# A change to a kernel

A Trainium2 kernel in raw Bass. Each change is traced through the code before it is run; then its result is given, and at the end why.

## The inputs

From the reference program:

~~~python
kernel_name = 'mk_macaron_d1_jaxref_r8_f244ec'
_drawn_inputs = setup_inputs
def setup_inputs(seed: int=0):
    np.random.seed(seed)
    _w = jnp.asarray
    def _L0_attn_setup():
        import jax, jax.numpy as jnp
        import numpy as np
        B, T, D, P, ALPHA, PR = (4, 512, 128, 64, 4, 64)
        key = jax.random.key(seed)
        ks = jax.random.split(key, 9)
        g = lambda k, shape, scale: jax.random.normal(k, shape, jnp.float32) * scale
        return {'x': jax.random.normal(ks[0], (B, T, D), jnp.float32), 'W_toP': g(ks[1], (D, P), D ** (-0.5)), 'W_U': g(ks[2], (D, P, ALPHA), D ** (-0.5)), 'W_F': g(ks[3], (D, P), D ** (-0.5)), 'W_V': g(ks[4], (P, ALPHA), 1.0), 'W_lam': g(ks[5], (P, PR), P ** (-0.5)), 'B_mat': g(ks[6], (P, PR), P ** (-0.5)), 'C_mat': g(ks[7], (PR, P), PR ** (-0.5)), 'W_fromP': g(ks[8], (P, D), P ** (-0.5))}
    _L0_attn_in = _L0_attn_setup()
    def _L0_ffn_setup():
        import jax, jax.numpy as jnp
        import numpy as np
        HIDDEN = 128
        NUM_EXPERTS = 8
        TOP_K = 2
        B, S = (2, 256)
        key = jax.random.key(seed)
        k1, k2, k3, k4, k5 = jax.random.split(key, 5)
        d, dff, E = (HIDDEN, 4 * HIDDEN, NUM_EXPERTS)
        x = jax.random.normal(k1, (B, S, d), dtype=jnp.float32)
        W1 = jax.random.normal(k2, (E, d, dff), dtype=jnp.float32) * (1.0 / np.sqrt(d))
        b1 = jax.random.normal(k3, (E, dff), dtype=jnp.float32) * 0.01
        W2 = jax.random.normal(k4, (E, dff, d), dtype=jnp.float32) * (1.0 / np.sqrt(dff))
        b2 = jax.random.normal(k5, (E, d), dtype=jnp.float32) * 0.01
        return {'x': x, 'W1': W1, 'b1': b1, 'W2': W2, 'b2': b2}
    _L0_ffn_in = _L0_ffn_setup()
    _d = {'L0_attn_x': _L0_attn_in['x'], 'L0_attn_W_toP': _L0_attn_in['W_toP'], 'L0_attn_W_U': _L0_attn_in['W_U'], 'L0_attn_W_F': _L0_attn_in['W_F'], 'L0_attn_W_V': _L0_attn_in['W_V'], 'L0_attn_W_lam': _L0_attn_in['W_lam'], 'L0_attn_B_mat': _L0_attn_in['B_mat'], 'L0_attn_C_mat': _L0_attn_in['C_mat'], 'L0_attn_W_fromP': _L0_attn_in['W_fromP'], 'L0_ffn_W1': _L0_ffn_in['W1'], 'L0_ffn_b1': _L0_ffn_in['b1'], 'L0_ffn_W2': _L0_ffn_in['W2'], 'L0_ffn_b2': _L0_ffn_in['b2']}
    _x0 = _d['L0_attn_x']
    _d['L0_attn_x'] = jax.random.normal(jax.random.fold_in(jax.random.key(seed), 1), (16, 512, 128), dtype=_x0.dtype)
    del _x0
    return _d
def setup_inputs(seed=0):
    import zlib
    import numpy as np
    out = dict(_drawn_inputs(seed))
    spreads = {}
    factors = {'L0_ffn_b1': 8.0, 'L0_ffn_b2': 8.0}
    for name, (base, spread) in spreads.items():
        noise = np.random.default_rng([zlib.crc32(name.encode()), seed]).standard_normal(out[name].shape)
        drawn = base * np.exp(spread * noise) if base else spread * noise
        out[name] = jnp.asarray(drawn.astype(out[name].dtype))
    for name, factor in factors.items():
        out[name] = (out[name] * factor).astype(out[name].dtype)
    return out
~~~

## The kernel

This version passes the check below. Parts that the changes do not touch are left out, as marked.

~~~python
from contextlib import ExitStack
import concourse.bass as bass
from concourse import mybir
F32, F16, I32 = mybir.dt.float32, mybir.dt.float16, mybir.dt.int32
ALU = mybir.AluOpType
ACT = mybir.ActivationFunctionType
AX = mybir.AxisListType
PE_E, ACT_E, DVE_E = mybir.EngineType.PE, mybir.EngineType.Activation, mybir.EngineType.DVE
P = 128
EPS = 1e-5
def macaron_kernel(nc, x, W_toP, W_U, W_F, W_V, W_lam, B_mat, C_mat, W_fromP, W1, b1, W2, b2, out):
    B, T, D = x.shape
    E, _, DFF = W1.shape
    R = W_lam.shape[1]
    NA = W_U.shape[2]
    N = B * T
    NT = N // P
    FT = 256
    SUB = FT // P
    NJ = N // FT + E - 1
    NB = NJ * SUB
    CH = DFF // P
    RW = D + 2
    SLOTS = 4
    LOOPED = (NJ - SLOTS - 3) // SLOTS * SLOTS
    AHEAD, BEHIND = 3, 2
    XC = 8
    NX = NT // XC
    NPAIR = B // 2
    GRP = 16
    WS = CH * 2 * P
    assert D == P and T == 4 * P and N // 2 >= 2048 and NJ % 2 == 1 and XC * P == 2 * T
    x_t = x.rearrange("b (t p) d -> p (b t) d", p=P)
    with ExitStack() as ctx:
        def sb(name, shape, dt=F32):
            return ctx.enter_context(nc.sbuf_tensor(name, shape, dt))
        def sem(name):
            return ctx.enter_context(nc.semaphore(name))
# ... lines 39 to 42 left out
        ps = ctx.enter_context(nc.psum_tensor("ps", [P, 8, 512], F32))
        H = [ps[:, 2 * e:2 * e + 2, :].rearrange("p a (b n) -> p (a b) n", n=FT) for e in range(2)]
        Y = [ps[:, 4 + k, :].rearrange("p (s n) -> p s n", s=SUB) for k in range(2)]
        XTP = ps[:, 6, 0:FT]
        X = sb("X", [P, NT, RW])
        bn = sb("bn", [P, NT, 6])
        w1s = sb("w1s", [P, E, WS], F16)
        w2s = sb("w2s", [P, E, CH, 2 * P], F16)
        w1r = sb("w1r", [P, E, DFF])
        w2r = sb("w2r", [P, E, CH, D])
        b1r = sb("b1r", [E * CH, P])
# ... lines 54 to 67 stand in the diff
        upper16 = sb("upper16", [P, P], F16)
# ... lines 69 to 75 stand in the diff
        jstart_i = sb("jstart_i", [P, NJ + 1], I32)
        jstart = sb("jstart", [P, NJ + 1])
        cls_s = sb("cls_s", [P, NT])
# ... lines 79 to 86 left out
        n8 = sb("n8", [P, E])
        n8_i = sb("n8_i", [P, E], I32)
# ... lines 89 to 95 stand in the diff
        b_i = sb("b_i", [P, NT], I32)
        gm = sb("gm", [P, NT // GRP, NB])
        g_f = sb("g_f", [P, NB])
# ... lines 99 to 108 left out
        l_a = sb("l_a", [P, NT])
        l_b = sb("l_b", [P, NT])
        l_c = sb("l_c", [P, NT])
# ... lines 112 to 118 stand in the diff
        xlo = [sb(f"xlo{k}", [P, FT], F16) for k in range(2)]
        h32 = [sb(f"h32_{e}", [P, CH, FT]) for e in range(2)]
        hhi = [[sb(f"hhi{k}{e}", [P, CH, FT], F16) for e in range(2)] for k in range(2)]
        hlo = [[sb(f"hlo{k}{e}", [P, CH, FT], F16) for e in range(2)] for k in range(2)]
        O = [sb(f"O{k}", [P, SUB, D]) for k in range(SLOTS)]
        wtop = sb("wtop", [P, R])
        wu = sb("wu", [P, R, NA])
        wv = sb("wv", [P, R, NA])
        wt = sb("wt", [P, R])
        wtT = sb("wtT", [R, P])
        wf = sb("wf", [P, R])
        bm = sb("bm", [R, R])
        cm = sb("cm", [R, R])
        cT2 = sb("cT2", [R, 2 * R])
        wfp = sb("wfp", [R, D])
        wA = sb("wA", [P, 2 * R])
        wB = sb("wB", [P, 2 * R])
        wL = sb("wL", [P, P])
        m1 = sb("m1", [P, D])
        m2 = [sb(f"m2{h}", [P, D]) for h in range(2)]
        pool1 = w1r[:].rearrange("p e f -> p (e f)")
        pool2 = w2r[:].rearrange("p e c d -> p (e c d)")
        XN = [pool2[:, k * XC * D:(k + 1) * XC * D].rearrange("p (t d) -> p t d", d=D) for k in range(2)]
        XT = [pool2[:, (2 + k) * XC * D:(3 + k) * XC * D].rearrange("p (h t) -> p h t", h=2) for k in range(2)]
        FG = pool1[:, 0:T]
        UU, LAM, SS = ([pool1[:, (1 + 2 * i + k) * T:(2 + 2 * i + k) * T] for k in range(2)] for i in range(3))
        x_in = [sem(f"x_in{c}") for c in range(NX)]
        x1_in = [sem(f"x1_in{c}") for c in range(NX)]
        w_in = [sem(f"w_in{i}") for i in range(4)]
        a_in = sem("a_in")
        zero_row = sem("zero_row")
        rows_out = [sem("rows_out0"), sem("rows_out1")]
# ... lines 151 to 167 stand in the diff
        pool_past = sem("pool_past")
        gath = [sem(f"gath{k}") for k in range(SLOTS)]
# ... lines 170 to 178 left out
        res_done = sem("res_done")
        y_ready = sem("y_ready")
# ... lines 181 to 187 stand in the diff
        mu = sem("mu")
        mfg = sem("mfg")
# ... lines 190 to 232 left out
        def table(engine, tab, width, top, back=0):
            held = {}
            def load(off, t, n):
# ... lines 236 to 238 left out
                _, vals = nc.values_load_multi_w_load_instructions(
                    tab[0:1, bass.ds(t * (SLOTS * width) + tiles[0] * width, len(tiles) * width)], engines=[engine],
                    min_val=0, max_val=top,
                    skip_runtime_bounds_check_because="the table is worked out from classes clamped to 0 .. E - 1")
                for i, m in enumerate(tiles):
                    held[m] = vals[i * width:(i + 1) * width]
# ... lines 245 to 275 stand in the diff
            for k in range(SLOTS):
                sp.wait_ge(scat[k], 16 * SUB * of_slot(k))
# ... lines 278 to 284 stand in the diff
            for k in range(SLOTS):
                sp.wait_ge(scat[k], 2 * 16 * SUB * of_slot(k))
        @block.gpsimd
        def _(pool):
            nc.gpsimd.iota(iota_i[:], [[1, P]], base=0, channel_multiplier=0)
            nc.gpsimd.iota(tokid_i[:], [[0, NT // GRP], [P, GRP]], base=1, channel_multiplier=1)
            nc.gpsimd.iota(jstart_i[:], [[FT, NJ + 1]], base=0, channel_multiplier=0).then_inc(const_pool, 1)
            pool.wait_ge(const_dve, 2)
            nc.gpsimd.affine_select(out=ident[:], in_=ident[:], compare_op=ALU.is_equal, fill=0.0, base=0,
# ... lines 294 to 300 stand in the diff
                        nc.gpsimd.indirect_dma_start(
                            out=G[tile.slot][:, s, :], out_offset=None, in_=rows,
# ... lines 303 to 309 left out
                def step(tile, loop=False):
                    if tile.off == -1:
                        pool.wait_ge(route_ready, 1 + r)
                        pool.wait_ge(rows_out[r], 32 if r == 0 else 16 * (NPAIR // 2))
# ... lines 314 to 331 left out
                        scatter(tile + -BEHIND, idx)
# ... lines 333 to 352 stand in the diff
                    act.wait_ge(h_ready[e], tile.done())
                    if tile.off >= 1:
                        act.wait_ge(lo_done[e], (tile + -1).done())
                    bias = b1t[:, bass.ds(held[tile.off][e], CH)]
                    for c in range(CH):
                        ins = nc.scalar.activation(h32[e][:, c, :], H[e][:, c, :], ACT.Relu,
                                                   bias=bias[:, c:c + 1])
                    ins.then_inc(relu_done[e], 1)
                def step(tile, loop=False):
                    if has(tile, loop, 0):
                        relu(tile, 0)
                    if has(tile, loop, 1):
# ... lines 365 to 368 left out
                        nc.scalar.activation(xhi[nxt.k][:], XTP, ACT.Copy).then_inc(xhi_ready, 1)
                    if has(tile, loop, 0):
# ... lines 371 to 374 left out
                        nc.scalar.activation(hhi[tile.k][1][:], h32[1][:], ACT.Copy).then_inc(hi_act, 1)
# ... lines 376 to 398 stand in the diff
                    act.wait_ge(mlam, q)
                nc.scalar.activation(FG[R:2 * R, :], ps[R:2 * R, 2, :], ACT.Sigmoid)
                nc.scalar.activation(FG[0:R, :], ps[0:R, 3, :], ACT.Sigmoid).then_inc(mfg, 1)
                if q >= 2:
                    act.wait_ge(mscan, q - 1)
                nc.scalar.activation(UU[q % 2][0:R, :], ps[0:R, 2, :], ACT.Copy)
                nc.scalar.activation(UU[q % 2][R:2 * R, :], ps[R:2 * R, 3, :], ACT.Copy).then_inc(muu, 1)
                if q + 1 < NPAIR:
# ... lines 407 to 440 stand in the diff
                held, load = table(PE_E, tab_w[:].rearrange("p j e -> p (j e)"), 2, (E - 1) * WS, back=1)
                w1v = w1s[:].rearrange("p e f -> p (e f)")
                w2v = w2s[:].rearrange("p e c f -> p (e c f)")
                def layer1(tile, e):
# ... lines 445 to 447 left out
                    for c in range(CH):
# ... lines 449 to 453 left out
                        ins = nc.tensor.matmul(o, lo, xhi[tile.k][:], start=False, stop=True)
                    ins.then_inc(h_ready[e], 1)
# ... lines 456 to 471 left out
                def step(tile, loop=False):
# ... lines 473 to 475 left out
                    if nxt:
# ... lines 477 to 479 left out
                        for s in range(SUB):
                            ins = nc.tensor.transpose(XTP[:, s * P:(s + 1) * P], xn[:, s, :], ident[:])
                        ins.then_inc(xt_ready, 1)
# ... lines 483 to 487 left out
                        layer2(tile + -1, 1)
# ... lines 489 to 495 stand in the diff
                if q >= 1:
                    pe.wait_ge(mev, q)
                for u in range(XC):
                    ins = nc.tensor.transpose(ps[:, u // 4, (u % 4) * P:(u % 4 + 1) * P], XN[q % 2][:, u, :], ident[:])
                ins.then_inc(mxt, 1)
            def outp(q):
# ... lines 502 to 509 left out
                ins.then_inc(mout, 1)
            pe.wait_ge(att_w, 1)
            xpose(0)
            for q in range(NPAIR):
# ... lines 514 to 518 left out
                nc.tensor.matmul(ps[:, 3, :], wB[:], XT[q % 2][:, 1, :], start=True, stop=True).then_inc(mu, 1)
# ... lines 520 to 524 left out
                nc.tensor.matmul(ps[:, 4, :], wL[:], FG[:], start=True, stop=True).then_inc(mlam, 1)
# ... lines 526 to 529 left out
            ffn(1)
# ... lines 531 to 541 stand in the diff
            v.memset(upper16[:], 1.0).then_inc(const_dve, 1)
# ... lines 543 to 548 stand in the diff
            for g in range(1, NT // GRP):
# ... lines 550 to 594 stand in the diff
                v.tensor_tensor(r_a[:], r_f[:], cls_s[:], ALU.is_gt)
                link(v.tensor_tensor(r_b[:], r_f[:], cls_s[:], ALU.is_lt))
# ... lines 597 to 603 left out
                v.tensor_tensor(oh[:], r_f[:, None, :].to_broadcast([P, E, NT]),
                                iota_f[:, 0:E].rearrange("p (e a) -> p e a", a=1).to_broadcast([P, E, NT]),
                                ALU.is_equal).then_inc(oh_ready, 1)
# ... lines 607 to 624 left out
                v.tensor_scalar(a_i[:], r_i[:], 7, None, ALU.arith_shift_right)
# ... lines 626 to 641 stand in the diff
                link(v.tensor_scalar(tcls[:], tcls[:], float(E - 1), None, ALU.min))
                link(v.tensor_scalar(tcl1[:], tcls[:], float(E - 1), -float(E), ALU.is_ge, ALU.mult))
                link(v.scalar_tensor_tensor(out=tcl1[:], in0=tcls[:], scalar=1.0, in1=tcl1[:], op0=ALU.add, op1=ALU.add))
                for col, (src, by) in enumerate(((tcls, WS), (tcl1, WS), (tcls, CH), (tcl1, CH), (tcls, D))):
                    ins = v.tensor_scalar(tabf[:, col, :], src[:], float(by), None, ALU.mult)
# ... lines 647 to 658 left out
                link(v.tensor_scalar(s_f[:], g_f[:], 0.0, float(2 * N + 1), ALU.is_equal, ALU.mult))
# ... lines 660 to 709 stand in the diff
                def normalise(tile):
# ... lines 711 to 713 left out
                    for s in range(SUB):
                        g = G[tile.slot]
                        ins = v.tensor_scalar(xn[:, s, :], g[:, s, 0:D], g[:, s, D:D + 1], g[:, s, D + 1:D + 2],
                                              ALU.subtract, ALU.mult)
                    ins.then_inc(xn_ready, 1)
                def step(tile, loop=False):
# ... lines 720 to 730 left out
                    if has(tile, loop, 0):
# ... lines 732 to 739 left out
                        ins.then_inc(res_done, 1)
                    if has(tile, loop, 2):
                        normalise(tile + 2)
                    if tile.off >= 1:
# ... lines 744 to 746 left out
                        v.scalar_tensor_tensor(out=o, in0=Y[prev.k][:, :, 0:P], scalar=scl[:, 2:3], in1=o, op0=ALU.mult,
                                               op1=ALU.add).then_inc(y_half, 1)
                        dve.wait_ge(y_half, prev.done())
                        v.scalar_tensor_tensor(out=o, in0=Y[prev.k][:, :, P:2 * P], scalar=scl[:, 2:3], in1=o,
                                               op0=ALU.mult, op1=ALU.add).then_inc(o_ready, 1)
                    if has(tile, loop, 0):
                        dve.wait_ge(hi_act, tile.done())
                        v.tensor_tensor(hlo[tile.k][1][:], h32[1][:], hhi[tile.k][1][:],
# ... lines 755 to 770 stand in the diff
                    s = slice(q * XC + 4 * h, q * XC + 4 * h + 4)
                    ins = v.tensor_tensor(X[:, s, 0:D], X[:, s, 0:D],
# ... lines 773 to 798 stand in the diff
        'L0_attn_B_mat', 'L0_attn_C_mat', 'L0_attn_W_fromP', 'L0_ffn_W1', 'L0_ffn_b1', 'L0_ffn_W2', 'L0_ffn_b2']
# ... lines 800 to 815 left out
~~~

## The check

Each version is built for the chip and then run in the instruction-level simulator with its race detector on. The run must end, and the outputs must be finite and agree with the reference within bounds. A version can fail by a data race, a semaphore race, a deadlock, NaN or inf, wrong values, a read of memory that it has not written, or a refusal by the build. The simulator fills memory that was never written with NaN and refuses most reads of bytes that still belong to an earlier tile.

## Change 1, to the kernel above

~~~diff
--- before.py
+++ after.py
@@ -54,14 +54,16 @@
         b1t = sb("b1t", [P, E * CH])
         b2r = sb("b2r", [P, E, D])
         b2t = sb("b2t", [P, E, D])
-        onehot_b = sb("onehot_b", [P, NT, P], F16)
-        onehot_a = sb("onehot_a", [P, NT, NB], F16)
+        onehot_b = sb("onehot_b", [P, NT // GRP, P, GRP], F16)
+        onehot_a = sb("onehot_a", [P, NT // GRP, NB, GRP], F16)
+        iota_rep = sb("iota_rep", [P, P, GRP], F16)
         sq = sb("sq", [P, 4])
         zeros = sb("zeros", [P, RW])
         sq_junk = sb("sq_junk", [P, E * CH])
-        scl = sb("scl", [P, 4])
-        scl_i = sb("scl_i", [P, 4], I32)
-        sbit = sb("sbit", [P, 4], I32)
+        sums = sb("sums", [P, 3])
+        scl_i = sb("scl_i", [P, 3], I32)
+        scl = scl_i[:].bitcast(F32)
+        sbit = sb("sbit", [P, 3], I32)
         ident = sb("ident", [P, P])
         ones = sb("ones", [P, P])
         ones16 = sb("ones16", [P, P], F16)
@@ -69,7 +71,6 @@
         ones_row = sb("ones_row", [P, E * NT], F16)
         iota_i = sb("iota_i", [P, P], I32)
         iota_f = sb("iota_f", [P, P])
-        iota_h = sb("iota_h", [P, P], F16)
         tokid_i = sb("tokid_i", [P, NT // GRP, GRP], I32)
         tokid = sb("tokid", [P, NT], F16)
         goff = sb("goff", [P, NT // GRP])
@@ -89,7 +90,6 @@
         pc = sb("pc", [P, E + 1])
         sh8 = sb("sh8", [P, E])
         pos = sb("pos", [P, NT])
-        a_f = sb("a_f", [P, NT])
         b_h = sb("b_h", [P, NT], F16)
         a_h = sb("a_h", [P, NT], F16)
         a_i = sb("a_i", [P, NT], I32)
@@ -112,7 +112,6 @@
         l_v = sb("l_v", [P, NT])
         l_i = sb("l_i", [P, NT], I32)
         l_y = sb("l_y", [P, NT])
-        nmr = sb("nmr", [P, NT])
         G = [sb(f"G{k}", [P, SUB, RW]) for k in range(SLOTS)]
         xn = sb("xn", [P, SUB, D])
         xhi = [sb(f"xhi{k}", [P, FT], F16) for k in range(2)]
@@ -151,17 +150,35 @@
         const_pool = sem("const_pool")
         const_dve = sem("const_dve")
         dve_step = sem("dve_step")
+        pool_step = sem("pool_step")
         sq_done = sem("sq_done")
-        misc_pe = sem("misc_pe")
+        sum_pe = sem("sum_pe")
+        sum_in = sem("sum_in")
         scale_ready = sem("scale_ready")
-        w_hi = sem("w_hi")
-        w_split = sem("w_split")
-        att_dve = sem("att_dve")
+        b1_scaled = sem("b1_scaled")
+        b1_t = sem("b1_t")
+        w1_hi = sem("w1_hi")
+        w1_full = sem("w1_full")
+        w2_hi = sem("w2_hi")
+        w1_split = sem("w1_split")
+        w2_split = sem("w2_split")
+        b2_ready = sem("b2_ready")
+        att_pool = sem("att_pool")
+        att_t = sem("att_t")
+        att_ts = sem("att_ts")
+        att_m = sem("att_m")
         att_w = sem("att_w")
+        iota_ready = sem("iota_ready")
         stats_ready = sem("stats_ready")
+        bn2_done = sem("bn2_done")
+        ln2_ready = [sem(f"ln2_ready{g}") for g in range(NPAIR // 2)]
+        bn3_done = sem("bn3_done")
+        ln3_ready = [sem(f"ln3_ready{g}") for g in range(NPAIR // 2)]
         oh_ready = sem("oh_ready")
         rank_ready = sem("rank_ready")
-        sel_ready = sem("sel_ready")
+        sel_a = sem("sel_a")
+        sel_b = sem("sel_b")
+        sel_tok = sem("sel_tok")
         perm_ready = sem("perm_ready")
         route_ready = sem("route_ready")
         idx_staged = sem("idx_staged")
@@ -181,7 +198,6 @@
         y_half = sem("y_half")
         o_ready = sem("o_ready")
         scat = [sem(f"scat{k}") for k in range(SLOTS)]
-        ln2_ready = sem("ln2_ready")
         mxn = sem("mxn")
         mxt = sem("mxt")
         mev = sem("mev")
@@ -245,31 +261,54 @@
             return held, load
         def has(tile, loop, ahead):
             return loop or 0 <= tile.off + ahead < NJ
+        def fused(v, link, out, tmp, in0, scalar, in1, op0, op1):
+            if v is nc.vector:
+                return v.scalar_tensor_tensor(out=out, in0=in0, scalar=scalar, in1=in1, op0=op0, op1=op1)
+            link(v.tensor_scalar(tmp, in0, scalar, None, op0))
+            return v.tensor_tensor(out, tmp, in1, op1)
+        def moments(v, link, t0, n):
+            s = slice(t0, t0 + n)
+            a, b, c, w, y, yi = (z[:, s] for z in (l_a, l_b, l_c, l_v, l_y, l_i))
+            me, qe, mo, qo = (bn[:, s, i] for i in (1, 2, 4, 5))
+            v.tensor_tensor(a, me, mo, ALU.add)
+            v.tensor_tensor(b, me, mo, ALU.subtract)
+            link(v.tensor_tensor(c, qe, qo, ALU.add))
+            v.tensor_scalar(X[:, s, D], a, 0.5, None, ALU.mult)
+            link(fused(v, link, w, y, b, 0.25, b, ALU.mult, ALU.mult))
+            link(fused(v, link, b, c, c, 1.0 / D, w, ALU.mult, ALU.add))
+            link(v.tensor_scalar(w, b, EPS, None, ALU.add))
+            link(v.tensor_scalar(yi, w.bitcast(I32), -0.5, float(0x5F3759DF), ALU.mult, ALU.add))
+            g = yi.bitcast(F32)
+            for _ in range(3):
+                link(v.tensor_tensor(a, g, g, ALU.mult))
+                link(fused(v, link, c, a, a, -0.5, w, ALU.mult, ALU.mult))
+                link(fused(v, link, y, c, c, 1.5, g, ALU.add, ALU.mult))
+                g = y
+            return v.tensor_copy(X[:, s, D + 1], y)
+        def class_sum(v, link, t0, n):
+            s = slice(t0, t0 + n)
+            link(v.tensor_tensor(l_a[:, s], X[:, s, 0], X[:, s, 1], ALU.add))
+            link(fused(v, link, l_b[:, s], l_c[:, s], X[:, s, D], -2.0, l_a[:, s], ALU.mult, ALU.add))
+            return v.tensor_tensor(cls_s[:, s], l_b[:, s], l_y[:, s], ALU.mult)
+        def chain(eng, step_done):
+            count = [0]
+            def link(ins):
+                count[0] += 1
+                ins.then_inc(step_done, 1)
+                eng.wait_ge(step_done, count[0])
+            return link
         @block.sync
         def _(sp):
-            for c in range(2):
+            for c in range(NX):
                 sp.dma_start(X[:, c * XC:(c + 1) * XC, 0:D], x_t[:, c * XC:(c + 1) * XC, :]).then_inc(x_in[c], 16)
             sp.dma_start(w1r[:], W1.rearrange("e d f -> d e f")).then_inc(w_in[0], 16)
-            for c in range(2, 5):
-                sp.dma_start(X[:, c * XC:(c + 1) * XC, 0:D], x_t[:, c * XC:(c + 1) * XC, :]).then_inc(x_in[c], 16)
             sp.dma_start(w2r[:], W2.rearrange("e (c p) d -> p e c d", p=P)).then_inc(w_in[2], 16)
-            for c in range(5, NX):
-                sp.dma_start(X[:, c * XC:(c + 1) * XC, 0:D], x_t[:, c * XC:(c + 1) * XC, :]).then_inc(x_in[c], 16)
-            sp.dma_start(b1r[:], b1.rearrange("e (c p) -> (e c) p", p=P)).then_inc(w_in[1], 16)
-            sp.dma_start(b2r[:], b2.rearrange("e d -> (e d)")[None, :].to_broadcast([P, E * D]).rearrange("p (e d) -> p e d", e=E)).then_inc(w_in[3], 16)
-            sp.dma_start(wtop[:], W_toP).then_inc(a_in, 16)
-            sp.dma_start(wu[:], W_U).then_inc(a_in, 16)
-            sp.dma_start(wv[:], W_V.rearrange("p a -> (p a)")[None, :].to_broadcast([P, R * NA]).rearrange("p (r a) -> p r a", a=NA)).then_inc(a_in, 16)
-            sp.dma_start(wf[:], W_F).then_inc(a_in, 16)
-            sp.dma_start(bm[:], B_mat).then_inc(a_in, 16)
-            sp.dma_start(cm[:], C_mat).then_inc(a_in, 16)
-            sp.dma_start(wfp[:], W_fromP).then_inc(a_in, 16)
+            sp.dma_start(b2r[:], b2.rearrange("e d -> (e d)")[None, :].to_broadcast([P, E * D]).rearrange(
+                "p (e d) -> p e d", e=E)).then_inc(w_in[3], 16)
             sp.wait_ge(const_dve, 1)
-            sp.dma_start(wL[0:R, R:2 * R], W_lam).then_inc(a_in, 16)
-            sp.dma_start(wL[R:2 * R, 0:R], W_lam).then_inc(a_in, 16)
             sp.dma_start(rows[0:1, :], zeros[0:1, 0:RW]).then_inc(zero_row, 16)
+            sp.wait_ge(stats_ready, 1)
             for g in range(2):
-                sp.wait_ge(stats_ready, g + 1)
                 s = slice(g * NT // 2, (g + 1) * NT // 2)
                 sp.dma_start(rows_t[:, s, :], X[:, s, :]).then_inc(rows_out[0], 16)
             sp.wait_ge(rows_out[0], 32)
@@ -278,7 +317,7 @@
             for c in range(NX):
                 sp.dma_start(X[:, c * XC:(c + 1) * XC, 0:D], x1_t[:, c * XC:(c + 1) * XC, :]).then_inc(x1_in[c], 16)
             for g in range(NPAIR // 2):
-                sp.wait_ge(stats_ready, 2 + g + 1)
+                sp.wait_ge(ln3_ready[g], 1)
                 s = slice(2 * g * XC, 2 * (g + 1) * XC)
                 sp.dma_start(rows_t[:, s, :], X[:, s, :]).then_inc(rows_out[1], 16)
             sp.wait_ge(rows_out[1], 16 * NPAIR // 2)
@@ -294,7 +333,59 @@
                                     pattern=[[-1, P]], channel_multiplier=1)
             nc.gpsimd.affine_select(out=upper16[:], in_=upper16[:], compare_op=ALU.is_gt, fill=0.0, base=0,
                                     pattern=[[1, P]], channel_multiplier=-1).then_inc(const_pool, 1)
+            link = chain(pool, pool_step)
+            g = nc.gpsimd
+            pool.wait_ge(a_in, 16 * 9)
+            link(g.tensor_tensor(wu[:], wu[:], wv[:], ALU.mult))
+            for a in range(NA):
+                ins = g.tensor_tensor(wt[:], wu[:, :, a], (wt if a else wtop)[:], ALU.add)
+                if a < NA - 1:
+                    link(ins)
+            ins.then_inc(att_pool, 1)
+            g.tensor_copy(wA[:, R:2 * R], wf[:])
+            g.tensor_copy(wB[:, 0:R], wf[:]).then_inc(att_pool, 1)
+            def exponent(col, bound):
+                link(g.tensor_scalar(sbit[:, col], bound.bitcast(I32), 2.0 ** -23, 60.0, ALU.mult, ALU.max))
+                link(g.tensor_scalar(sbit[:, col], sbit[:, col], -0.5, (156.0 + 254.0) / 2 - 0.25, ALU.mult, ALU.add))
+            def power(col):
+                return g.tensor_scalar(scl_i[:, col], sbit[:, col], 2.0 ** 23, None, ALU.mult)
+            c1, c2, c3 = slice(0, 1), slice(1, 2), slice(2, 3)
+            pool.wait_ge(sum_in, 1)
+            link(g.tensor_scalar(sums[:, c2], sums[:, c2], 4.0, None, ALU.mult))
+            link(g.tensor_scalar(sums[:, c1], sums[:, c1], 4.0 * D, None, ALU.mult))
+            link(g.tensor_tensor(sums[:, c1], sums[:, c1], sums[:, c2], ALU.add))
+            exponent(c1, sums[:, c1])
+            power(c1).then_inc(scale_ready, 1)
+            pool.wait_ge(w1_full, 1)
+            g.tensor_tensor(w1s[:, :, DFF:2 * DFF], w1r[:], w1s[:, :, 0:DFF], ALU.subtract).then_inc(w1_split, 1)
+            pool.wait_ge(w_in[3], 16)
+            g.tensor_tensor(b2t[:, 0:E - 1, :], b2r[:, 0:E - 1, :], b2r[:, 1:E, :], ALU.add)
+            link(g.tensor_tensor(b2t[:, E - 1, :], b2r[:, E - 1, :], b2r[:, 0, :], ALU.add))
+            g.tensor_scalar(b2t[:], b2t[:], 0.25, None, ALU.mult).then_inc(b2_ready, 1)
+            pool.wait_ge(sum_in, 2)
+            exponent(c2, sums[:, c3])
+            power(c2).then_inc(scale_ready, 1)
+            link(g.tensor_tensor(sbit[:, c3], sbit[:, c1], sbit[:, c2], ALU.add))
+            link(g.tensor_scalar(sbit[:, c3], sbit[:, c3], -1.0, 3.0 * 127.0 - 2.0, ALU.mult, ALU.add))
+            power(c3).then_inc(scale_ready, 1)
+            def middle():
+                def second(g2):
+                    pool.wait_ge(bn2_done, g2)
+                    moments(g, link, 2 * g2 * XC, 2 * XC).then_inc(ln2_ready[g2], 1)
+                second(1)
+                for g3 in range(NPAIR // 2 - 1):
+                    if g3 + 2 < NPAIR // 2:
+                        second(g3 + 2)
+                    pool.wait_ge(bn3_done, g3 + 1)
+                    link(moments(g, link, 2 * g3 * XC, 2 * XC))
+                    class_sum(g, link, 2 * g3 * XC, 2 * XC).then_inc(ln3_ready[g3], 1)
             for r in range(2):
+                if r == 1:
+                    middle()
+                for k in range(NT // GRP if r == 1 else 0):
+                    pool.wait_ge(sel_a, k + 1)
+                    g.tensor_tensor(onehot_a[:, k], onehot_a[:, k], tokid[:, None, k * GRP:(k + 1) * GRP].to_broadcast(
+                        [P, NB, GRP]), ALU.mult).then_inc(sel_tok, 1)
                 dst = x1d if r == 0 else out.rearrange("b t d -> (b t) d")
                 def gather(tile, idx):
                     for s in range(SUB):
@@ -333,20 +424,53 @@
                 steps(pool, r, step, None, NJ - 1 + BEHIND)
         @block.scalar
         def _(act):
+            nc.scalar.dma_start(b1r[:], b1.rearrange("e (c p) -> (e c) p", p=P)).then_inc(w_in[1], 16)
+            nc.scalar.dma_start(wtop[:], W_toP).then_inc(a_in, 16)
+            nc.scalar.dma_start(wu[:], W_U).then_inc(a_in, 16)
+            nc.scalar.dma_start(wv[:], W_V.rearrange("p a -> (p a)")[None, :].to_broadcast([P, R * NA]).rearrange(
+                "p (r a) -> p r a", a=NA)).then_inc(a_in, 16)
+            nc.scalar.dma_start(wf[:], W_F).then_inc(a_in, 16)
+            nc.scalar.dma_start(bm[:], B_mat).then_inc(a_in, 16)
+            nc.scalar.dma_start(cm[:], C_mat).then_inc(a_in, 16)
+            nc.scalar.dma_start(wfp[:], W_fromP).then_inc(a_in, 16)
             act.wait_ge(const_dve, 1)
-            nc.scalar.activation(sq[:, 3:4], zeros[:, 0:1], ACT.Relu)
+            nc.scalar.dma_start(wL[0:R, R:2 * R], W_lam).then_inc(a_in, 16)
+            nc.scalar.dma_start(wL[R:2 * R, 0:R], W_lam).then_inc(a_in, 16)
+            nc.scalar.activation(sq[:, 3:4], zeros[:, 0:1], ACT.Sigmoid)
+            act.wait_ge(const_dve, 4)
+            nc.scalar.activation(iota_rep[:], iota_f[:].rearrange("p (n a) -> p n a", a=1).to_broadcast([P, P, GRP]),
+                                 ACT.Copy).then_inc(iota_ready, 1)
+            act.wait_ge(att_t, 1)
+            nc.scalar.activation(wtT[:], ps[0:R, 5, 0:P], ACT.Copy)
+            nc.scalar.activation(cT2[:, 0:R], ps[0:R, 4, 0:R], ACT.Copy)
+            nc.scalar.activation(cT2[:, R:2 * R], ps[0:R, 4, 0:R], ACT.Copy).then_inc(att_ts, 1)
+            act.wait_ge(att_m, 1)
+            act.wait_ge(att_pool, 2)
+            nc.scalar.activation(wA[:, 0:R], ps[:, 3, 0:R], ACT.Copy)
+            nc.scalar.activation(wB[:, R:2 * R], ps[:, 3, 0:R], ACT.Copy)
+            nc.scalar.activation(m1[:], ps[:, 2, 0:D], ACT.Copy)
+            nc.scalar.activation(m2[0][0:R, :], ps[0:R, 5, FT:FT + D], ACT.Copy)
+            nc.scalar.activation(m2[1][R:2 * R, :], ps[R:2 * R, 5, FT:FT + D], ACT.Copy).then_inc(att_w, 1)
+            act.wait_ge(b1_t, 1)
+            nc.scalar.activation(sq_junk[:], ps[:, 6, FT:FT + E * CH], ACT.Square, accum_out=sq[:, 1:2])
             act.wait_ge(w_in[0], 16)
-            nc.scalar.activation(onehot_b[:, 0:32, :].rearrange("p a b -> p (a b)"), w1r[:].rearrange("p e f -> p (e f)"),
-                                 ACT.Square, accum_out=sq[:, 0:1])
+            nc.scalar.activation(w1s[:, :, 0:DFF], w1r[:], ACT.Square,
+                                 accum_out=sq[:, 0:1]).then_inc(sq_done, 1)
+            act.wait_ge(sum_pe, 1)
+            nc.scalar.activation(sums[:, 0:2], ps[:, 6, 0:2], ACT.Copy).then_inc(sum_in, 1)
+            act.wait_ge(scale_ready, 1)
+            nc.scalar.activation(w1s[:, :, 0:DFF], w1r[:], ACT.Identity, scale=scl[:, 0:1]).then_inc(w1_hi, 1)
+            act.wait_ge(w1_hi, 1)
+            nc.scalar.activation(w1r[:], w1r[:], ACT.Identity, scale=scl[:, 0:1]).then_inc(w1_full, 1)
+            nc.scalar.activation(b1t[:], ps[:, 6, FT:FT + E * CH], ACT.Identity, scale=scl[:, 0:1]).then_inc(b1_scaled, 1)
             act.wait_ge(w_in[2], 16)
-            nc.scalar.activation(onehot_b[:, 32:64, :].rearrange("p a b -> p (a b)"), w2r[:].rearrange("p e c f -> p (e c f)"),
-                                 ACT.Square, accum_out=sq[:, 1:2])
-            act.wait_ge(misc_pe, 1)
-            nc.scalar.activation(sq_junk[:], ps[:, 7, 0:E * CH], ACT.Square,
+            nc.scalar.activation(w2s[:, :, :, 0:P], w2r[:], ACT.Square,
                                  accum_out=sq[:, 2:3]).then_inc(sq_done, 1)
-            act.wait_ge(scale_ready, 1)
-            nc.scalar.activation(w1s[:, :, 0:DFF], w1r[:], ACT.Identity, scale=scl[:, 0:1]).then_inc(w_hi, 1)
-            nc.scalar.activation(w2s[:, :, :, 0:P], w2r[:], ACT.Identity, scale=scl[:, 1:2]).then_inc(w_hi, 1)
+            act.wait_ge(sum_pe, 2)
+            nc.scalar.activation(sums[:, 2:3], ps[:, 6, 2:3], ACT.Copy).then_inc(sum_in, 1)
+            act.wait_ge(scale_ready, 2)
+            nc.scalar.activation(w2s[:, :, :, 0:P], w2r[:], ACT.Identity, scale=scl[:, 1:2]).then_inc(w2_hi, 1)
+            act.wait_ge(b1_scaled, 1)
             def ffn(r):
                 held, load = table(ACT_E, tab_b1[:].rearrange("p j e -> p (j e)"), 2, (E - 1) * CH)
                 def relu(tile, e):
@@ -376,23 +500,12 @@
                 act.wait_ge(route_ready, 1 + r)
                 steps(act, r, step, load, NJ - 1)
             ffn(0)
-            def norm(q):
-                act.wait_ge(ln2_ready, q // 2 + 1)
-                if q >= 2:
-                    act.wait_ge(mxt, q - 1)
-                for u in range(XC):
-                    t = q * XC + u
-                    ins = nc.scalar.activation(XN[q % 2][:, u, :], X[:, t, 0:D], ACT.Identity,
-                                               bias=nmr[:, t:t + 1], scale=X[:, t, D + 1:D + 2])
-                ins.then_inc(mxn, 1)
             def evac(q):
                 act.wait_ge(mxt, q + 1)
                 if q >= 2:
                     act.wait_ge(mout, q - 1)
                 nc.scalar.activation(XT[q % 2][:], ps[:, 0:2, :], ACT.Copy).then_inc(mev, 1)
-            norm(0)
             evac(0)
-            norm(1)
             for q in range(NPAIR):
                 act.wait_ge(mu, q + 1)
                 if q >= 1:
@@ -407,34 +520,36 @@
                     evac(q + 1)
                 act.wait_ge(mlam, q + 1)
                 nc.scalar.activation(LAM[q % 2][:], ps[:, 4, :], ACT.Sigmoid).then_inc(msig, 1)
-                if q + 2 < NPAIR:
-                    norm(q + 2)
             ffn(1)
         @block.tensor
         def _(pe):
             pe.wait_ge(const_pool, 2)
             pe.wait_ge(const_dve, 3)
             pe.wait_ge(w_in[1], 16)
-            nc.tensor.transpose(ps[:, 7, 0:E * CH], b1r[:], ident[0:E * CH, 0:E * CH]).then_inc(misc_pe, 1)
-            pe.wait_ge(att_dve, 1)
+            nc.tensor.transpose(ps[:, 6, FT:FT + E * CH], b1r[:], ident[0:E * CH, 0:E * CH]).then_inc(b1_t, 1)
+            pe.wait_ge(att_pool, 1)
             nc.tensor.transpose(ps[0:R, 5, 0:P], wt[:], ident[:])
-            nc.tensor.transpose(ps[0:R, 4, 0:R], cm[:], ident[0:R, 0:R]).then_inc(misc_pe, 1)
-            pe.wait_ge(att_dve, 2)
+            nc.tensor.transpose(ps[0:R, 4, 0:R], cm[:], ident[0:R, 0:R]).then_inc(att_t, 1)
+            pe.wait_ge(att_ts, 1)
             nc.tensor.matmul(ps[:, 3, 0:R], wtT[:], bm[:], start=True, stop=True)
             nc.tensor.matmul(ps[:, 2, 0:D], wtT[:], wfp[:], start=True, stop=True)
-            nc.tensor.matmul(ps[:, 1, 0:D], cT2[:], wfp[:], start=True, stop=True).then_inc(misc_pe, 1)
+            nc.tensor.matmul(ps[:, 5, FT:FT + D], cT2[:], wfp[:], start=True, stop=True).then_inc(att_m, 1)
             pe.wait_ge(sq_done, 1)
-            nc.tensor.matmul(ps[:, 6, 0:3], ones[:], sq[:, 0:3], start=True, stop=True).then_inc(misc_pe, 1)
+            nc.tensor.matmul(ps[:, 6, 0:2], ones[:], sq[:, 0:2], start=True, stop=True).then_inc(sum_pe, 1)
             def sort(r):
                 pe.wait_ge(oh_ready, r + 1)
                 o = oh[:].rearrange("p e t -> p (e t)")
                 nc.tensor.matmul(ps[:, 0, :], upper16[:], o, start=True, stop=True)
                 nc.tensor.matmul(ps[:, 1, :], ones16[:], o, start=True, stop=True).then_inc(rank_ready, 1)
+                if r == 0:
+                    pe.wait_ge(sq_done, 2)
+                    nc.tensor.matmul(ps[:, 6, 2:3], ones[:], sq[:, 2:3], start=True, stop=True).then_inc(sum_pe, 1)
                 for t in range(NT):
-                    if t % GRP == 0:
-                        pe.wait_ge(sel_ready, r * (NT // GRP) + t // GRP + 1)
-                    g = t // GRP
-                    ins = nc.tensor.matmul(ps[:, 7, g * NB:(g + 1) * NB], onehot_b[:, t, :], onehot_a[:, t, :],
+                    g, u = t // GRP, t % GRP
+                    if u == 0:
+                        pe.wait_ge(sel_b, r * (NT // GRP) + g + 1)
+                        pe.wait_ge(sel_tok, r * (NT // GRP) + g + 1)
+                    ins = nc.tensor.matmul(ps[:, 7, g * NB:(g + 1) * NB], onehot_b[:, g, :, u], onehot_a[:, g, :, u],
                                            start=(t == 0), stop=(t == NT - 1), skip_group_check=True)
                 ins.then_inc(perm_ready, 1)
             def ffn(r):
@@ -489,7 +604,8 @@
                 pe.wait_ge(route_ready, 1 + r)
                 steps(pe, r, step, load, NJ)
             sort(0)
-            pe.wait_ge(w_split, 2)
+            pe.wait_ge(w1_split, 1)
+            pe.wait_ge(w2_split, 1)
             ffn(0)
             def xpose(q):
                 pe.wait_ge(mxn, q + 1)
@@ -531,11 +647,11 @@
         @block.vector
         def _(dve):
             v = nc.vector
-            count = [0]
-            def link(ins):
-                count[0] += 1
-                ins.then_inc(dve_step, 1)
-                dve.wait_ge(dve_step, count[0])
+            link = chain(dve, dve_step)
+            def row_stats(c):
+                for t in range(c * XC, (c + 1) * XC):
+                    ins = v.bn_stats(bn[:, t, :], X[:, t, 0:D])
+                return ins
             v.memset(zeros[:], 0.0)
             v.memset(wL[:], 0.0).then_inc(const_dve, 1)
             v.memset(ident[:], 1.0)
@@ -543,6 +659,8 @@
             v.memset(ones[:], 1.0)
             v.memset(ones16[:], 1.0)
             v.memset(ones_row[:], 1.0)
+            v.memset(m2[0][R:2 * R, :], 0.0)
+            v.memset(m2[1][0:R, :], 0.0)
             v.memset(t8[:, 0:1], 0.0)
             v.memset(pc[:, 0:1], 0.0)
             v.memset(places[:], 0)
@@ -550,45 +668,16 @@
                 v.memset(goff[:, g:g + 1], float(g * GRP * P))
             v.memset(goff[:, 0:1], 0.0).then_inc(const_dve, 1)
             dve.wait_ge(const_pool, 1)
-            v.tensor_copy(iota_f[:], iota_i[:])
-            v.tensor_copy(iota_h[:], iota_i[:])
+            v.tensor_copy(iota_f[:], iota_i[:]).then_inc(const_dve, 1)
             v.tensor_copy(jstart[:], jstart_i[:])
             link(v.tensor_copy(tokid[:], tokid_i[:].rearrange("p g t -> p (g t)")))
-            def moments(t0, n):
-                s = slice(t0, t0 + n)
-                a, b, c, w, y, yi = (z[:, s] for z in (l_a, l_b, l_c, l_v, l_y, l_i))
-                me, qe, mo, qo = (bn[:, s, i] for i in (1, 2, 4, 5))
-                v.tensor_tensor(a, me, mo, ALU.add)
-                v.tensor_tensor(b, me, mo, ALU.subtract)
-                link(v.tensor_tensor(c, qe, qo, ALU.add))
-                v.tensor_scalar(X[:, s, D], a, 0.5, None, ALU.mult)
-                link(v.scalar_tensor_tensor(out=w, in0=b, scalar=0.25, in1=b, op0=ALU.mult, op1=ALU.mult))
-                link(v.scalar_tensor_tensor(out=b, in0=c, scalar=1.0 / D, in1=w, op0=ALU.mult, op1=ALU.add))
-                link(v.tensor_scalar(w, b, EPS, None, ALU.add))
-                link(v.tensor_scalar(yi, w.bitcast(I32), 1, None, ALU.arith_shift_right))
-                link(v.tensor_scalar(yi, yi, -1.0, float(0x5F3759DF), ALU.mult, ALU.add))
-                g = yi.bitcast(F32)
-                for _ in range(4):
-                    link(v.tensor_tensor(a, g, g, ALU.mult))
-                    link(v.scalar_tensor_tensor(out=c, in0=a, scalar=-0.5, in1=w, op0=ALU.mult, op1=ALU.mult))
-                    link(v.scalar_tensor_tensor(out=y, in0=c, scalar=1.5, in1=g, op0=ALU.add, op1=ALU.mult))
-                    g = y
-                v.tensor_copy(X[:, s, D + 1], y)
-            def class_sum(t0, n):
-                s = slice(t0, t0 + n)
-                link(v.tensor_tensor(l_a[:, s], X[:, s, 0], X[:, s, 1], ALU.add))
-                link(v.scalar_tensor_tensor(out=l_b[:, s], in0=X[:, s, D], scalar=-2.0, in1=l_a[:, s],
-                                            op0=ALU.mult, op1=ALU.add))
-                return v.tensor_tensor(cls_s[:, s], l_b[:, s], l_y[:, s], ALU.mult)
-            for g in range(2):
-                for c in range(g * NX // 2, (g + 1) * NX // 2):
-                    dve.wait_ge(x_in[c], 16)
-                    for t in range(c * XC, (c + 1) * XC):
-                        ins = v.bn_stats(bn[:, t, :], X[:, t, 0:D])
-                link(ins)
-                moments(g * NT // 2, NT // 2)
-                link(class_sum(g * NT // 2, NT // 2))
-                v.tensor_copy(l_c[:, 0:1], l_y[:, 0:1]).then_inc(stats_ready, 1)
+            for c in range(NX):
+                dve.wait_ge(x_in[c], 16)
+                ins = row_stats(c)
+            link(ins)
+            moments(v, link, 0, NT).then_inc(stats_ready, 1)
+            dve.wait_ge(stats_ready, 1)
+            link(class_sum(v, link, 0, NT))
             def sort(r):
                 link(v.tensor_copy(r_i[:], cls_s[:]))
                 link(v.tensor_copy(r_f[:], r_i[:]))
@@ -626,16 +715,20 @@
                 link(v.tensor_scalar(b_i[:], r_i[:], P - 1, None, ALU.bitwise_and))
                 v.tensor_copy(a_h[:], a_i[:])
                 link(v.tensor_copy(b_h[:], b_i[:]))
+                if r == 0:
+                    dve.wait_ge(iota_ready, 1)
                 for g in range(NT // GRP):
                     s = slice(g * GRP, (g + 1) * GRP)
-                    def wide(z, n):
-                        return z[:, s].rearrange("p (t a) -> p t a", a=1).to_broadcast([P, GRP, n])
-                    link(v.tensor_tensor(onehot_a[:, s, :], wide(a_h, NB),
-                                         iota_h[:, None, 0:NB].to_broadcast([P, GRP, NB]), ALU.is_equal))
-                    v.tensor_tensor(onehot_b[:, s, :], wide(b_h, P),
-                                    iota_h[:, None, :].to_broadcast([P, GRP, P]), ALU.is_equal)
-                    v.tensor_tensor(onehot_a[:, s, :], onehot_a[:, s, :], wide(tokid, NB),
-                                    ALU.mult).then_inc(sel_ready, 1)
+                    ins = v.tensor_tensor(onehot_a[:, g], iota_rep[:, 0:NB, :], a_h[:, None, s].to_broadcast([P, NB, GRP]),
+                                          ALU.is_equal)
+                    if r == 0:
+                        link(ins)
+                        v.tensor_tensor(onehot_a[:, g], onehot_a[:, g], tokid[:, None, s].to_broadcast([P, NB, GRP]),
+                                        ALU.mult).then_inc(sel_tok, 1)
+                    else:
+                        ins.then_inc(sel_a, 1)
+                    v.tensor_tensor(onehot_b[:, g], iota_rep[:], b_h[:, None, s].to_broadcast([P, P, GRP]),
+                                    ALU.is_equal).then_inc(sel_b, 1)
                 link(v.tensor_tensor(tcmp[:], jstart[:].rearrange("p (j a) -> p j a", a=1).to_broadcast([P, NJ + 1, E]),
                                      pc[:, None, 1:E + 1].to_broadcast([P, NJ + 1, E]), ALU.is_ge))
                 link(v.tensor_reduce(tcls[:], tcmp[:], AX.X, ALU.add))
@@ -660,50 +753,12 @@
                 v.scalar_tensor_tensor(out=places[:, AHEAD + BEHIND:, SUB:2 * SUB], in0=g_f[:].rearrange("p (j s) -> p j s", s=SUB),
                                        scalar=-1.0, in1=s_f[:].rearrange("p (j s) -> p j s", s=SUB), op0=ALU.add,
                                        op1=ALU.add).then_inc(route_ready, 1)
-            dve.wait_ge(a_in, 16 * 9)
-            link(v.tensor_tensor(wu[:], wu[:], wv[:], ALU.mult))
-            link(v.tensor_reduce(wt[:], wu[:], AX.X, ALU.add))
-            v.tensor_tensor(wt[:], wt[:], wtop[:], ALU.add).then_inc(att_dve, 1)
-            dve.wait_ge(misc_pe, 2)
-            v.tensor_copy(wtT[:], ps[0:R, 5, 0:P])
-            v.tensor_copy(cT2[:, 0:R], ps[0:R, 4, 0:R])
-            v.tensor_copy(cT2[:, R:2 * R], ps[0:R, 4, 0:R]).then_inc(att_dve, 1)
-            dve.wait_ge(misc_pe, 3)
-            v.memset(m2[0][R:2 * R, :], 0.0)
-            v.memset(m2[1][0:R, :], 0.0)
-            v.tensor_copy(wA[:, 0:R], ps[:, 3, 0:R])
-            v.tensor_copy(wB[:, R:2 * R], ps[:, 3, 0:R])
-            v.tensor_copy(wA[:, R:2 * R], wf[:])
-            v.tensor_copy(wB[:, 0:R], wf[:])
-            v.tensor_copy(m1[:], ps[:, 2, 0:D])
-            v.tensor_copy(m2[0][0:R, :], ps[0:R, 1, 0:D])
-            v.tensor_copy(m2[1][R:2 * R, :], ps[R:2 * R, 1, 0:D]).then_inc(att_w, 1)
-            dve.wait_ge(misc_pe, 4)
-            v.tensor_copy(scl[:, 0:3], ps[:, 6, 0:3])
-            link(v.tensor_copy(b1t[:], ps[:, 7, 0:E * CH]))
-            link(v.tensor_scalar(scl[:, 2:3], scl[:, 2:3], 4.0, None, ALU.mult))
-            link(v.scalar_tensor_tensor(out=scl[:, 0:1], in0=scl[:, 0:1], scalar=4.0 * D, in1=scl[:, 2:3],
-                                        op0=ALU.mult, op1=ALU.add))
-            link(v.tensor_scalar(sbit[:, 0:2], scl[:, 0:2].bitcast(I32), 23, None, ALU.arith_shift_right))
-            link(v.tensor_scalar(sbit[:, 0:2], sbit[:, 0:2], 60.0, None, ALU.max))
-            link(v.tensor_scalar(sbit[:, 0:2], sbit[:, 0:2], -1.0, 156.0 + 254.0, ALU.mult, ALU.add))
-            link(v.tensor_scalar(sbit[:, 0:2], sbit[:, 0:2], 1, None, ALU.arith_shift_right))
-            link(v.tensor_tensor(sbit[:, 2:3], sbit[:, 0:1], sbit[:, 1:2], ALU.add))
-            link(v.tensor_scalar(sbit[:, 2:3], sbit[:, 2:3], -1.0, 3.0 * 127.0 - 2.0, ALU.mult, ALU.add))
-            link(v.tensor_scalar(scl_i[:, 0:3], sbit[:, 0:3], 23, None, ALU.arith_shift_left))
-            link(v.tensor_copy(scl[:, 0:3], scl_i[:, 0:3].bitcast(F32)))
-            v.tensor_scalar(b1t[:], b1t[:], scl[:, 0:1], None, ALU.mult).then_inc(scale_ready, 1)
-            dve.wait_ge(w_in[3], 16)
-            v.tensor_tensor(b2t[:, 0:E - 1, :], b2r[:, 0:E - 1, :], b2r[:, 1:E, :], ALU.add)
-            link(v.tensor_tensor(b2t[:, E - 1, :], b2r[:, E - 1, :], b2r[:, 0, :], ALU.add))
-            link(v.tensor_scalar(b2t[:], b2t[:], 0.25, None, ALU.mult))
-            dve.wait_ge(w_hi, 1)
-            v.scalar_tensor_tensor(out=w1s[:, :, DFF:2 * DFF], in0=w1r[:], scalar=scl[:, 0:1], in1=w1s[:, :, 0:DFF],
-                                   op0=ALU.mult, op1=ALU.subtract).then_inc(w_split, 1)
             sort(0)
-            dve.wait_ge(w_hi, 2)
+            dve.wait_ge(w2_hi, 1)
             v.scalar_tensor_tensor(out=w2s[:, :, :, P:2 * P], in0=w2r[:], scalar=scl[:, 1:2], in1=w2s[:, :, :, 0:P],
-                                   op0=ALU.mult, op1=ALU.subtract).then_inc(w_split, 1)
+                                   op0=ALU.mult, op1=ALU.subtract).then_inc(w2_split, 1)
+            dve.wait_ge(b2_ready, 1)
+            dve.wait_ge(scale_ready, 3)
             def ffn(r):
                 held, load = table(DVE_E, tab_b2[:], 1, (E - 1) * D)
                 b2v = b2t[:].rearrange("p e d -> p (e d)")
@@ -755,16 +810,20 @@
                                         ALU.subtract).then_inc(lo_done[1], 1)
                 steps(dve, r, step, load, NJ)
             ffn(0)
-            def ln2(g):
+            def stats2(g):
                 for c in (2 * g, 2 * g + 1):
                     dve.wait_ge(x1_in[c], 16)
-                    for t in range(c * XC, (c + 1) * XC):
-                        ins = v.bn_stats(bn[:, t, :], X[:, t, 0:D])
-                link(ins)
-                moments(2 * g * XC, 2 * XC)
-                s = slice(2 * g * XC, 2 * (g + 1) * XC)
-                v.scalar_tensor_tensor(out=nmr[:, s], in0=X[:, s, D], scalar=-1.0, in1=l_y[:, s], op0=ALU.mult,
-                                       op1=ALU.mult).then_inc(ln2_ready, 1)
+                    ins = row_stats(c)
+                return ins
+            def norm(q):
+                dve.wait_ge(ln2_ready[q // 2], 1)
+                if q >= 2:
+                    dve.wait_ge(mxt, q - 1)
+                for u in range(XC):
+                    t = q * XC + u
+                    ins = v.tensor_scalar(XN[q % 2][:, u, :], X[:, t, 0:D], X[:, t, D:D + 1], X[:, t, D + 1:D + 2],
+                                          ALU.subtract, ALU.mult)
+                ins.then_inc(mxn, 1)
             def add_out(q):
                 dve.wait_ge(mout, q + 1)
                 for h in range(2):
@@ -773,26 +832,34 @@
                                           ps[:, 5 + h, :].rearrange("p (t d) -> p t d", d=D), ALU.add)
                 ins.then_inc(mx2, 1)
                 dve.wait_ge(mx2, q + 1)
-                for t in range(q * XC, (q + 1) * XC):
-                    ins = v.bn_stats(bn[:, t, :], X[:, t, 0:D])
-                link(ins)
+                ins = row_stats(q)
                 if q % 2:
-                    moments((q - 1) * XC, 2 * XC)
-                    link(class_sum((q - 1) * XC, 2 * XC))
-                    v.tensor_copy(l_c[:, 0:1], l_y[:, 0:1]).then_inc(stats_ready, 1)
-            ln2(0)
+                    ins.then_inc(bn3_done, 1)
+            last = NPAIR // 2 - 1
+            link(stats2(0))
+            moments(v, link, 0, 2 * XC).then_inc(ln2_ready[0], 1)
+            stats2(1).then_inc(bn2_done, 1)
+            norm(0)
+            norm(1)
             for q in range(NPAIR):
-                if q % 2 == 0 and q // 2 + 1 < NPAIR // 2:
-                    ln2(q // 2 + 1)
                 dve.wait_ge(msig, q + 1)
                 dve.wait_ge(muu, q + 1)
                 if q >= 2:
                     dve.wait_ge(mout, q - 1)
                 v.tensor_tensor_scan(SS[q % 2][:], LAM[q % 2][:], UU[q % 2][:], 0.0, ALU.mult,
                                      ALU.add).then_inc(mscan, 1)
+                if q + 2 < NPAIR:
+                    norm(q + 2)
+                if q % 2 == 0 and q // 2 + 2 <= last:
+                    stats2(q // 2 + 2).then_inc(bn2_done, 1)
                 if q >= 1:
                     add_out(q - 1)
             add_out(NPAIR - 1)
+            dve.wait_ge(bn3_done, last + 1)
+            link(moments(v, link, 2 * last * XC, 2 * XC))
+            class_sum(v, link, 2 * last * XC, 2 * XC).then_inc(ln3_ready[last], 1)
+            for g in range(last + 1):
+                dve.wait_ge(ln3_ready[g], 1)
             sort(1)
             ffn(1)
 _INS = ['L0_attn_x', 'L0_attn_W_toP', 'L0_attn_W_U', 'L0_attn_W_F', 'L0_attn_W_V', 'L0_attn_W_lam',
~~~

### Trace

1. Hunks, in order:
- Buffers: `onehot_a`/`onehot_b` are laid out `[P, 4, NB or P, 16]`. `iota_rep`, `sums` and a bitcast `scl` arrive; `iota_h`, `a_f` and `nmr` go.
- Semaphores are split by purpose: `pool_step`, `sum_pe`, `sum_in`, `sel_a`, `sel_b`, `sel_tok`, `bn2_done`, `bn3_done`, `ln2_ready[g]`, `ln3_ready[g]`.
- Helpers `fused`, `moments`, `class_sum` and `chain` are shared; Newton steps drop from 4 to 3.
- SP: all x loads come first, small weights leave, and round 1 waits on `ln3_ready`.
- Pool: attention weights, scales, w1 low half, `b2t`, middle moments, token multiply.
- ACT: small DMAs, `iota_rep`, PSUM evacuations (banks 2 to 6), squares, w1 scaling; `norm` is removed.
- PE: b1 transpose moves to bank 6, cT2 product to bank 5, sums are split, one-hot reads are strided.
- DVE: setup is removed, `norm` is added, statistics are reordered.

2. Sizes: NT=64, E=8, NJ=39, NB=78, NX=NPAIR=8, R=64. `iota_rep` takes 128*16*2 = 4096 bytes per partition. `iota_h`, `a_f` and `nmr` return 256 each, so growth is near 3.3 KiB. The full total cannot be formed because declarations are left out. The large printed buffers come to roughly 180 KiB against about 208 KiB usable.

3. Does early setup close on itself? `a_in` gets seven plus two DMAs on ACT, and `pool.wait_ge(a_in, 16 * 9)` needs 144. The wL DMAs follow `const_dve` 1, the wL memset. `const_dve` then reaches 2 (upper16), 3 (goff) and 4 (`iota_f`). The fourth needs only `const_pool` 1, sent by Pool before its wait for 2. ACT reads `iota_f` after 4. No cycle.

4. Attention weights. Pool links `wu*wv`, then adds `wtop` and four `wu[:, :, a]` slices with links between; the last add raises `att_pool`. PE transposes to banks 5 and 4, ACT copies after `att_t`, PE multiplies to banks 3, 2 and 5 columns 256..383 after `att_ts`, and ACT reads after `att_m`. Each bank has one user at a time. The `m2` memsets precede `const_dve` 3, and ACT has waited for 4. wA/wB halves from `wf` carry `att_pool` 2, which ACT awaits before `att_w`. The wL loads reach PE through the same chain.

5. Bank 6: b1 transposed sits at columns 256..287, and PE then runs `start=True` sums into columns 0..1. Is b1 lost before `b1t` reads it? The Trainium skill's PSUM page says `first_mm` clears bits, not data, so b1 survives. For collisions, PE waits `sq_done` 1, after ACT's b1 square, and ACT waits `sum_pe` 1. The later column 2 matmul waits `sq_done` 2, raised by the w2 square that follows the `b1t` read on ACT's FIFO. ACT then waits `sum_pe` 2. Closed.

6. Can that second sum deadlock? PE sits in `sort(0)` after `rank_ready`. ACT's w2 square needs `scale_ready` 1 and `w_in[2]`; `scale_ready` 1 needs Pool, which needs `sum_in` 1. None needs PE's selection matmuls. DVE's `sort(0)` needs `iota_ready`, which ACT issues early. Pool reaches `route_ready` only after all three scales. No cycle.

7. Scale arithmetic. `sums` columns are W1, b1, W2. W1's squares sum to about 4096, times 512 is 2.1e6, biased exponent 148; (410-148)/2 gives 131, or 130 if conversion truncates. W2's sum near 1024 gives 136 or so. Integer rounding can shift a scale by a power of two, but column 3 is `381-2-(a+b)` from the same stored integers, so it remains the exact inverse times 1/4. W2 at 2^9 stays far below the fp16 limit. Multiplying by 2^23 is exact in fp32. Each `exponent` operation is linked before its reader.

8. w1 split: ACT writes hi, waits `w1_hi`, scales `w1r` in place and raises `w1_full`; Pool subtracts into columns DFF..2*DFF. PE waits `w1_split`. Square junk in `w1s` is followed by the hi write only after `sum_pe` 1. w2 has the same ordering through `sum_pe` 2, and DVE takes its low half after `w2_hi`. `b1t` is protected by `b1_scaled`; `b2t` and `scl[:, 2:3]` by `b2_ready` and `scale_ready` 3.

9. Does `fused` on Pool clobber an operand? Calls in `moments`: y=b*0.25, w=y*b; c=c/D, b=c+w; a=a*-0.5, c=a*w; c=c+1.5, y=c*g. No temporary is a later operand, and the two halves are linked. The seed now uses fp32 `-0.5*bits + magic`, rounding to a unit near 64 or 128, negligible. Newton error goes from about 3.4e-2 to 1.8e-3, 5e-6, then below fp32 rounding. Three steps suffice.

10. One-hots. `iota_rep[p,n,u]=n` is exact in fp16. `onehot_a[:, g, n, u]` compares n with `a_h` at 16g+u, and PE takes `[:, g, :, u]`, a step of 16 elements. `tokid` tops out at 1+127+15*128 = 2048, exact in fp16. Values match the old layout.

11. `sel_tok` has two incrementers. Round 0: DVE raises 1..4. Round 1: Pool raises 5..8, each after `sel_a` k+1, which DVE raises after all its own `sel_tok` increments. PE's waits 1..4 can be met only by DVE, and 5..8 only by Pool. `sel_b` counts 1..8 on DVE alone. DVE waits for `perm_ready` lie in omitted lines; the printed evidence does not contradict reuse in round 1, since `route_ready` depends on the permutation result.

12. Middle section counts. `stats2(1)` makes `bn2_done` 1; q=0 runs `stats2(2)`, making 2; q=2 runs `stats2(3)`, making 3; q=4 fails `4 <= 3`. Pool's `second(1)`, `(2)`, `(3)` wait 1, 2, 3. `bn3_done` rises at `add_out(1)`, `(3)`, `(5)`, `(7)` to 4. Pool takes 1..3 and DVE takes the last group after 4.

13. Cycle through `norm`? At q=2, `norm(4)` needs `ln2_ready[2]`; Pool runs `second(2)` before its first `bn3_done` wait, and its input was raised at q=0. At q=4, `norm(6)` needs `ln2_ready[3]`; Pool's `second(3)` needs `bn3_done` 1 (`add_out(1)`, at q=2) and `bn2_done` 3 (at q=2). Both are earlier. `norm(q+2)` waits `mxt` q+1, already implied by `muu` q+1. PE's next transpose needs at most `mxn` q+2, supplied one iteration before.

14. Races in that section. `add_out(q)` rewrites `bn` only after `norm(q)` waited `ln2_ready[q//2]`, raised at the end of Pool's reading chain (of DVE's own for group 0). Pool rewrites `X[:, s, D]` for round 1 after `bn3_done`, behind DVE's `norm` reads. The `l_*` slices of concurrent DVE and Pool work are disjoint: 48..63 against 32..47 at the end. `l_*` at 48..63, last written by Pool's `second(3)`, reach DVE through `ln2_ready[3]`. The first rows DMA read X before Pool passed `rows_out[0]` 32. `sort(1)` waits every `ln3_ready`, and SP's row writes wait the same.

15. Aliases: XN/XT lie in `w2r`, whose DVE reader is `w2_split`; SS, FG, UU and LAM lie in `w1r`, read last by Pool before `w1_split`. DVE passed `scale_ready` 3, and ACT is behind PE's waits through `h_ready`. Pool touches no PSUM.

16. No fault is established. The riskiest new accesses are Pool's group moments beside DVE's statistics, closed by `dve.wait_ge(ln2_ready[q // 2], 1)` and `pool.wait_ge(bn3_done, g3 + 1)`, and b1 kept in bank 6, closed by `pe.wait_ge(sq_done, 2)`. Residual risk is an unseen use of a removed name. The forecast is a pass.

Verdict before the run: it passes the check (chance of passing: 79 in 100).

### Result

The version passed the check.

## Why change 1 passed

A near version failed with a data race:

~~~text
RaceCondition: Single-core race (core 0)
WRITE(onehot_b) without proper synchronization with prior op WRITE(onehot_b) which is Activation instruction #27, but this WRITE is only synchronized with Activation instructions through #22.
Prior Instruction I-981 : ACT Activation wait:S[w_in2]>=16 out=[dt.float16@onehot_b_set:[[8192, 128], [1, 4096]], dt.float32@sq_set+2:[[4, 128], [1, 1]]] in=[dt.float32@w2r_set:[[4096, 128], [1, 4096]], 0, 1, 0] func=ActivationFunctionType.Square  update:S[sq_done]++1
[cut]
~~~

From that version to this one:

~~~diff
--- before.py
+++ after.py
@@ -452,9 +452,8 @@
             nc.scalar.activation(m2[0][0:R, :], ps[0:R, 5, FT:FT + D], ACT.Copy)
             nc.scalar.activation(m2[1][R:2 * R, :], ps[R:2 * R, 5, FT:FT + D], ACT.Copy).then_inc(att_w, 1)
-            scrap = onehot_b[:].rearrange("p g n t -> p (g n t)")
             act.wait_ge(b1_t, 1)
             nc.scalar.activation(sq_junk[:], ps[:, 6, FT:FT + E * CH], ACT.Square, accum_out=sq[:, 1:2])
             act.wait_ge(w_in[0], 16)
-            nc.scalar.activation(scrap[:, 0:E * DFF], w1r[:].rearrange("p e f -> p (e f)"), ACT.Square,
+            nc.scalar.activation(w1s[:, :, 0:DFF], w1r[:], ACT.Square,
                                  accum_out=sq[:, 0:1]).then_inc(sq_done, 1)
             act.wait_ge(sum_pe, 1)
@@ -466,5 +465,5 @@
             nc.scalar.activation(b1t[:], ps[:, 6, FT:FT + E * CH], ACT.Identity, scale=scl[:, 0:1]).then_inc(b1_scaled, 1)
             act.wait_ge(w_in[2], 16)
-            nc.scalar.activation(scrap[:, 0:E * DFF], w2r[:].rearrange("p e c f -> p (e c f)"), ACT.Square,
+            nc.scalar.activation(w2s[:, :, :, 0:P], w2r[:], ACT.Square,
                                  accum_out=sq[:, 2:3]).then_inc(sq_done, 1)
             act.wait_ge(sum_pe, 2)
~~~

The easiest place to break is the throwaway output of the Square activations. In the near version both went into the first 4096 elements of `onehot_b` (`scrap`), which DVE writes in `sort(0)` for groups 0 and 1. The message names the W2 square, ACT #27, and says the later write was ordered only through ACT #22. Counting back over the printed activations, #22 is likely the W1 square: PE waits `sq_done` 1 before `rank_ready`, so DVE inherits that one. PE waits `sq_done` 2 only after raising `rank_ready`, and DVE waits for nothing later from ACT before its first `onehot_b` write.

In the kernel before change 1 the scratch use of `onehot_b` was protected: DVE ran `dve.wait_ge(misc_pe, 4)` before `sort(0)`, behind the one `sq_done` after all three squares. The change removed that wait.

The passing version sends the junk to `w1s` and `w2s`. Their next writer is ACT itself, after `act.wait_ge(sum_pe, 1)` and `act.wait_ge(sum_pe, 2)`, which PE raises after `sq_done` 1 and 2. The deciding rule comes from the message: two writes to the same bytes by different engines need a chain of waits between them.

The trace in hindsight. Step 8 decided it: "Square junk in `w1s` is followed by the hi write only after `sum_pe` 1", with the same for w2. The trace never asks where the junk went before, or that `onehot_b` lost its DVE wait; step 16 ranks other accesses as riskier. Step 2's space total, step 11's reuse of the one-hots in round 1 and step 13's transpose timing rest on left-out lines. The pass settles them, and that the integer rounding of step 7 does no harm, for this build and simulator run only; the chip was not run.

To carry over. When a change splits or moves setup work that used a large buffer as scratch, name the next engine to write that buffer and find the wait that puts it after the last scratch write, not just after the first.
